# Two DRAM buffers for the split query/key parts, with fewer SP waits around the stack loads in both attention phases

A Trainium2 kernel in raw Bass, reviewed for correctness before it was run.

## The reference

~~~python
import numpy as np
import jax
import jax.numpy as jnp
def _softmax(x, axis=-1):
    return jax.nn.softmax(x, axis=axis)
def _gelu(x):
    return jax.nn.gelu(x, approximate=True)
def _silu(x):
    return jax.nn.silu(x)
def _sigmoid(x):
    return jax.nn.sigmoid(x)
def _layernorm(x, axis=-1, eps=1e-05):
    m = jnp.mean(x, axis=axis, keepdims=True)
    v = jnp.var(x, axis=axis, keepdims=True)
    return (x - m) / jnp.sqrt(v + eps)
def _scatter_add(tgt, idx, src, axis=0):
    return tgt.at[idx].add(src)
def _segment_sum(src, seg, n):
    return jax.ops.segment_sum(src, seg, n)
kernel_name = 'mk_hybrid_d1_jaxref_r8_34f014'
def setup_inputs(seed: int=0):
    np.random.seed(seed)
    _w = jnp.asarray
    def _L0_attn_a_setup():
        import jax, jax.numpy as jnp
        import numpy as np
        D_MODEL = 128
        N_HEADS = 16
        HEAD_DIM = D_MODEL // N_HEADS
        ROPE_BASE = 10000.0
        def _rope(q, k):
            S, Dh = (q.shape[1], q.shape[-1])
            inv_freq = 1.0 / ROPE_BASE ** (jnp.arange(0, Dh, 2, dtype=jnp.float32) / Dh)
            t = jnp.arange(S, dtype=jnp.float32)
            freqs = jnp.outer(t, inv_freq)
            emb = jnp.concatenate([freqs, freqs], axis=-1)
            cos = jnp.cos(emb)[None, :, None, :]
            sin = jnp.sin(emb)[None, :, None, :]
            def rotate_half(v):
                v1, v2 = (v[..., :Dh // 2], v[..., Dh // 2:])
                return jnp.concatenate([-v2, v1], axis=-1)
            return (q * cos + rotate_half(q) * sin, k * cos + rotate_half(k) * sin)
        key = jax.random.key(seed)
        ks = jax.random.split(key, 5)
        B, S = (1, 512)
        scale = 1.0 / np.sqrt(D_MODEL)
        x = jax.random.normal(ks[0], (B, S, D_MODEL), dtype=jnp.float32)
        Wq = jax.random.normal(ks[1], (D_MODEL, D_MODEL), dtype=jnp.float32) * scale
        Wk = jax.random.normal(ks[2], (D_MODEL, D_MODEL), dtype=jnp.float32) * scale
        Wv = jax.random.normal(ks[3], (D_MODEL, D_MODEL), dtype=jnp.float32) * scale
        Wo = jax.random.normal(ks[4], (D_MODEL, D_MODEL), dtype=jnp.float32) * scale
        return {'x': x, 'Wq': Wq, 'Wk': Wk, 'Wv': Wv, 'Wo': Wo}
    _L0_attn_a_in = _L0_attn_a_setup()
    def _L0_attn_b_setup():
        import jax, jax.numpy as jnp
        import numpy as np
        D_MODEL = 128
        D_QK = 128
        NUM_HEADS = 16
        HEAD_DIM = D_QK // NUM_HEADS
        V_DIM = D_MODEL // NUM_HEADS
        B, S = (2, 256)
        key = jax.random.key(seed)
        ks = jax.random.split(key, 9)
        sc = 0.02
        return {'x': jax.random.normal(ks[0], (B, S, D_MODEL), dtype=jnp.float32), 'Wqk': jax.random.normal(ks[1], (D_MODEL, 2 * D_QK), dtype=jnp.float32) * sc, 'bqk': jax.random.normal(ks[2], (2 * D_QK,), dtype=jnp.float32) * sc, 'Wv': jax.random.normal(ks[3], (D_MODEL, D_MODEL), dtype=jnp.float32) * sc, 'bv': jax.random.normal(ks[4], (D_MODEL,), dtype=jnp.float32) * sc, 'Wn': jax.random.normal(ks[5], (D_MODEL, NUM_HEADS), dtype=jnp.float32) * sc, 'bn': jax.random.normal(ks[6], (NUM_HEADS,), dtype=jnp.float32) * sc, 'Wo': jax.random.normal(ks[7], (D_MODEL, D_MODEL), dtype=jnp.float32) * sc, 'bo': jax.random.normal(ks[8], (D_MODEL,), dtype=jnp.float32) * sc}
    _L0_attn_b_in = _L0_attn_b_setup()
    def _L0_ffn_setup():
        import jax, jax.numpy as jnp
        import numpy as np
        D = 128
        H = 512
        E = 64
        K = 3
        B, S = (2, 256)
        C = 64
        key = jax.random.key(seed)
        ks = jax.random.split(key, 6)
        s = 0.02
        return {'x': jax.random.normal(ks[0], (B, S, D), jnp.float32), 'gate_w': jax.random.normal(ks[1], (D, E), jnp.float32) * s, 'gate_b': jnp.zeros((E,), jnp.float32), 'w1': jax.random.normal(ks[2], (E, D, H), jnp.float32) * s, 'b1': jnp.zeros((E, H), jnp.float32), 'w2': jax.random.normal(ks[3], (E, H, D), jnp.float32) * s, 'b2': jnp.zeros((E, D), jnp.float32)}
    _L0_ffn_in = _L0_ffn_setup()
    _d = {'L0_attn_a_x': _L0_attn_a_in['x'], 'L0_attn_a_Wq': _L0_attn_a_in['Wq'], 'L0_attn_a_Wk': _L0_attn_a_in['Wk'], 'L0_attn_a_Wv': _L0_attn_a_in['Wv'], 'L0_attn_a_Wo': _L0_attn_a_in['Wo'], 'L0_attn_b_Wqk': _L0_attn_b_in['Wqk'], 'L0_attn_b_bqk': _L0_attn_b_in['bqk'], 'L0_attn_b_Wv': _L0_attn_b_in['Wv'], 'L0_attn_b_bv': _L0_attn_b_in['bv'], 'L0_attn_b_Wn': _L0_attn_b_in['Wn'], 'L0_attn_b_bn': _L0_attn_b_in['bn'], 'L0_attn_b_Wo': _L0_attn_b_in['Wo'], 'L0_attn_b_bo': _L0_attn_b_in['bo'], 'L0_ffn_gate_w': _L0_ffn_in['gate_w'], 'L0_ffn_gate_b': _L0_ffn_in['gate_b'], 'L0_ffn_w1': _L0_ffn_in['w1'], 'L0_ffn_b1': _L0_ffn_in['b1'], 'L0_ffn_w2': _L0_ffn_in['w2'], 'L0_ffn_b2': _L0_ffn_in['b2']}
    _x0 = _d['L0_attn_a_x']
    _d['L0_attn_a_x'] = jax.random.normal(jax.random.fold_in(jax.random.key(seed), 1), (8, 512, 128), dtype=_x0.dtype)
    del _x0
    return _d
def reference(L0_attn_a_x, L0_attn_a_Wq, L0_attn_a_Wk, L0_attn_a_Wv, L0_attn_a_Wo, L0_attn_b_Wqk, L0_attn_b_bqk, L0_attn_b_Wv, L0_attn_b_bv, L0_attn_b_Wn, L0_attn_b_bn, L0_attn_b_Wo, L0_attn_b_bo, L0_ffn_gate_w, L0_ffn_gate_b, L0_ffn_w1, L0_ffn_b1, L0_ffn_w2, L0_ffn_b2):
    def _L0_attn_a_ref(x, Wq, Wk, Wv, Wo):
        import jax, jax.numpy as jnp
        import numpy as np
        D_MODEL = 128
        N_HEADS = 16
        HEAD_DIM = D_MODEL // N_HEADS
        ROPE_BASE = 10000.0
        def _rope(q, k):
            S, Dh = (q.shape[1], q.shape[-1])
            inv_freq = 1.0 / ROPE_BASE ** (jnp.arange(0, Dh, 2, dtype=jnp.float32) / Dh)
            t = jnp.arange(S, dtype=jnp.float32)
            freqs = jnp.outer(t, inv_freq)
            emb = jnp.concatenate([freqs, freqs], axis=-1)
            cos = jnp.cos(emb)[None, :, None, :]
            sin = jnp.sin(emb)[None, :, None, :]
            def rotate_half(v):
                v1, v2 = (v[..., :Dh // 2], v[..., Dh // 2:])
                return jnp.concatenate([-v2, v1], axis=-1)
            return (q * cos + rotate_half(q) * sin, k * cos + rotate_half(k) * sin)
        B, S, _ = x.shape
        H, Dh = (N_HEADS, HEAD_DIM)
        q = (x @ Wq.T).reshape(B, S, H, Dh)
        k = (x @ Wk.T).reshape(B, S, H, Dh)
        v = (x @ Wv.T).reshape(B, S, H, Dh)
        q, k = _rope(q, k)
        scale = 1.0 / np.sqrt(Dh)
        scores = jnp.einsum('bqhd,bkhd->bhqk', q, k) * scale
        causal = jnp.triu(jnp.ones((S, S), dtype=bool), k=1)
        scores = jnp.where(causal, -jnp.inf, scores)
        attn = jax.nn.softmax(scores, axis=-1)
        out = jnp.einsum('bhqk,bkhd->bqhd', attn, v).reshape(B, S, H * Dh)
        return out @ Wo.T
    def _L0_attn_b_ref(x, Wqk, bqk, Wv, bv, Wn, bn, Wo, bo):
        import jax, jax.numpy as jnp
        import numpy as np
        D_MODEL = 128
        D_QK = 128
        NUM_HEADS = 16
        HEAD_DIM = D_QK // NUM_HEADS
        V_DIM = D_MODEL // NUM_HEADS
        B, S = (2, 256)
        b, s, _ = x.shape
        qk = x @ Wqk + bqk
        v = x @ Wv + bv
        n = x @ Wn + bn
        qk = qk.reshape(b, s, 2, NUM_HEADS, HEAD_DIM)
        q, k = (qk[:, :, 0], qk[:, :, 1])
        v = v.reshape(b, s, NUM_HEADS, V_DIM)
        scores = jnp.einsum('bthd,bshd->bhts', q, k)
        mask = jnp.tril(jnp.ones((s, s), dtype=scores.dtype))
        n_exp = jnp.exp(jnp.transpose(n, (0, 2, 1)))
        attn = scores * mask / n_exp[:, :, :, None]
        ctx = jnp.einsum('bhts,bshd->bthd', attn, v)
        ctx = ctx.reshape(b, s, D_MODEL)
        return ctx @ Wo + bo
    def _L0_ffn_ref(x, gate_w, gate_b, w1, b1, w2, b2):
        import jax, jax.numpy as jnp
        import numpy as np
        D = 128
        H = 512
        E = 64
        K = 3
        B, S = (2, 256)
        C = 64
        xf = x.reshape(-1, D)
        T = xf.shape[0]
        logits = xf @ gate_w + gate_b
        top_l, top_i = jax.lax.top_k(logits, K)
        gates = jax.nn.softmax(top_l, axis=-1)
        fe = top_i.reshape(-1)
        fg = gates.reshape(-1)
        tok = jnp.repeat(jnp.arange(T), K)
        oh = jax.nn.one_hot(fe, E, dtype=jnp.int32)
        pos = (jnp.cumsum(oh, axis=0) * oh).sum(-1) - 1
        valid = pos < C
        buf = jnp.zeros((E, C, D), x.dtype).at[fe, pos].set(xf[tok], mode='drop')
        h = jax.nn.gelu(jnp.einsum('ecd,edh->ech', buf, w1) + b1[:, None, :], approximate=False)
        y = jnp.einsum('ech,ehd->ecd', h, w2) + b2[:, None, :]
        rows = y[fe, jnp.minimum(pos, C - 1)] * (fg * valid.astype(x.dtype))[:, None]
        out = jnp.zeros_like(xf).at[tok].add(rows)
        return out.reshape(x.shape)
    x = L0_attn_a_x
    x = x + _L0_attn_a_ref(_layernorm(x, axis=-1), L0_attn_a_Wq, L0_attn_a_Wk, L0_attn_a_Wv, L0_attn_a_Wo)
    x = x + _L0_ffn_ref(_layernorm(x, axis=-1), L0_ffn_gate_w, L0_ffn_gate_b, L0_ffn_w1, L0_ffn_b1, L0_ffn_w2, L0_ffn_b2)
    x = x + _L0_attn_b_ref(_layernorm(x, axis=-1), L0_attn_b_Wqk, L0_attn_b_bqk, L0_attn_b_Wv, L0_attn_b_bv, L0_attn_b_Wn, L0_attn_b_bn, L0_attn_b_Wo, L0_attn_b_bo)
    x = x + _L0_ffn_ref(_layernorm(x, axis=-1), L0_ffn_gate_w, L0_ffn_gate_b, L0_ffn_w1, L0_ffn_b1, L0_ffn_w2, L0_ffn_b2)
    return x
_drawn_inputs = setup_inputs
def setup_inputs(seed=0):
    import zlib
    import numpy as np
    out = dict(_drawn_inputs(seed))
    spreads = {'L0_ffn_gate_b': (0.0, 0.1), 'L0_ffn_b1': (0.0, 0.517), 'L0_ffn_b2': (0.0, 0.1)}
    factors = {'L0_attn_b_bn': 8.0}
    for name, (base, spread) in spreads.items():
        noise = np.random.default_rng([zlib.crc32(name.encode()), seed]).standard_normal(out[name].shape)
        drawn = base * np.exp(spread * noise) if base else spread * noise
        out[name] = jnp.asarray(drawn.astype(out[name].dtype))
    for name, factor in factors.items():
        out[name] = (out[name] * factor).astype(out[name].dtype)
    return out
~~~

## The kernel before

This version passed the check below.

Parts that the change does not touch are left out, as marked.

~~~python
from contextlib import ExitStack
import concourse.bass as bass
from concourse import mybir
F32 = mybir.dt.float32
BF16 = mybir.dt.bfloat16
U32 = mybir.dt.uint32
ALU = mybir.AluOpType
ACT = mybir.ActivationFunctionType
AX = mybir.AxisListType
P = 128
B, S, D = 8, 512, 128
H, DH = 16, 8
TB = S // P
NT = B * TB
E, HID, CAP, K = 64, 512, 64, 3
HC = HID // P
PAIRS = E // 2
RING = 8
BLOCK = 4
EPS = 1e-5
SCALE = 1.0 / DH ** 0.5
NEG = -1e30
NPARTS = 3
Q_ROWS = (0, 0, 1, 1, 0, 2)
K_ROWS = (0, 1, 0, 1, 2, 0)
KR = len(Q_ROWS) * DH
KM = KR + 2
UNITS = 20
BANKS = 40
HG = 8
QG = 4
GROUPS = H // QG
OUT_OF_RANGE = 8192.0
KEY_BANKS = ([[(h, 0, 0, 512)] for h in range(QG)] + [[(h, 1, 0, 384), (h, 3, 384, 128)] for h in range(QG)]
             + [[(h, 2, 0, 256), (h + 1, 2, 256, 256)] for h in (0, 2)])
QUERY_BANKS = [[(0, 3, 0, 512)], [(0, 0, 0, 128), (0, 2, 128, 384)], [(1, 3, 0, 512)],
               [(1, 0, 0, 128), (1, 2, 128, 384)], [(0, 1, 0, 256), (1, 1, 256, 256)]]
GROUP_UNITS = UNITS // GROUPS
PV_STEPS = ((1, (0,)), (3, (1, 3)), (4, (2,)))
PV_OF_UNIT = (1, 1, 2, 2, 3)
# ... lines 41 to 45 left out
A_ORDER = (("den", 0, 3), ("mt1", 1, 2), ("xt", 2, 0), ("q", 3, 0), ("qr", 4, 0), ("out", 5, 3), ("wo", 6, 3),
           ("k", 7, 0), ("kr", 8, 0), ("v", 9, 0), ("xt2", 10, 3), ("mt0", 12, 1), ("lg", 13, 3), ("pos", 16, 3))
C_ORDER = (("ctx", 0, 2), ("xt", 1, 0), ("wo", 2, 2), ("n", 3, 0), ("q", 4, 0), ("k", 5, 0), ("xt2", 7, 2),
           ("lg", 9, 2), ("pos", 12, 2))
C_KV, C_ST = 6, 7
# ... lines 51 to 68 left out
def place_of(h):
    return 64 * (h // HG), h % HG
def wait(eng, sem, count):
    if not isinstance(count, int) or count > 0:
        eng.wait_ge(sem, count)
def over_batches(eng, stages, body, chain=None, per=0):
    first = stages + stages % 2
    turns = (B - first) // 2
# ... lines 77 to 89 left out
def step_before(order, it, on, name):
# ... lines 91 to 93 left out
            return order[m], it
    for o in reversed(order):
        if not isinstance(it, int) or 0 <= it - 1 - o[2] < B:
            return o, it - 1
    return None
def over_pairs(eng, turn):
    for p in range(4):
        turn(p, p % RING, p % 2, True, p >= 1, p >= 2)
    turns = (PAIRS - 4) // RING
    with eng.Fori(0, turns) as i:
        for j in range(RING):
            turn(i * RING + (4 + j), (4 + j) % RING, j % 2, True, True, True)
    for p in range(4 + turns * RING, PAIRS + 2):
        turn(p, p % RING, p % 2, p < PAIRS, p <= PAIRS, True)
def flat(ap):
    return ap.rearrange("p a n -> p (a n)")
def build(nc, x, Wq, Wk, Wv, Wo, Wqk, bqk, bWv, bv, Wn, bn, bWo, bo, gate_w, gate_b, w1, b1, w2, b2,
          cosT, sinT, out):
    ctx = ExitStack()
    with ctx:
        def sb(name, shape, dt=F32):
            return ctx.enter_context(nc.sbuf_tensor(name, shape, dt))
        def sem(name):
            return ctx.enter_context(nc.semaphore(name))
        parts_d = [nc.dram_tensor(f"parts_{n}", (NPARTS, P, S), BF16, kind="Internal").ap() for n in "qk"]
        bucket_d = nc.dram_tensor("bucket", (E * CAP, D), F32, kind="Internal").ap()
        y_d = [nc.dram_tensor(f"expert_out_{n}", (E * CAP, D), F32, kind="Internal").ap() for n in range(2)]
        ident = sb("ident", [P, P])
        ident_b = sb("ident_b", [P, P], BF16)
        mask_q = sb("mask_q", [P, P], BF16)
        mask_k = sb("mask_k", [P, P], BF16)
        keep_k = sb("keep_k", [P, P])
        same_head = sb("same_head", [P, P])
        before = sb("before", [P, P], BF16)
        ones_b = sb("ones_b", [P, P], BF16)
        expert_no = sb("expert_no", [P, E])
        minus_half = sb("minus_half", [P, NT])
        zero1 = sb("zero1", [P, 1])
        pool_scratch, dve_scratch = sb("pool_scratch", [P, 96], BF16), sb("dve_scratch", [P, 96], BF16)
        pool_columns, dve_columns = iter(range(96)), iter(range(96))
        cossin = sb("cossin", [P, 2, S])
        wT = sb("wT", [P, 6, P])
        wq2_s = sb("wq2_s", [P, P])
        wkv_s = sb("wkv_s", [P, 2 * P])
        wn_s = sb("wn_s", [P, P])
        wo2_s = sb("wo2_s", [P, P])
        wn_in = sb("wn_in", [P, H])
        bq_s = sb("bq_s", [P, 2])
        bn_s = sb("bn_s", [P, 2])
# ... lines 143 to 162 left out
        xnT = sb("xnT", [P, S])
        rope = [sb(f"rope_{n}", [P, 2, S]) for n in "qk"]
        parts = [sb(f"parts_{n}s", [P, NPARTS, S], BF16) for n in "qk"]
        v_s = sb("v_s", [P, TB, P])
        sel_o = sb("sel_o", [P, 32])
        sel_d = sb("sel_d", [P, 32])
        bmax = sb("bmax", [P, BANKS * 4])
        negm = sb("negm", [P, 2, TB, HG])
        mbuf = sb("mbuf", [P, S])
        mparts = mbuf[0:HG, :].bitcast(BF16).rearrange("p (a s) -> p a s", a=2)
        o_s = sb("o_s", [P, GROUPS, S])
        den_s = sb("den_s", [P, S])
# ... lines 175 to 214 left out
        hpre = probs[:, 0:1, :].rearrange("p b (q a c n) -> p (b q) a c n", q=2, a=2, c=HC)
        hact = probs[:, 1:2, :].rearrange("p b (q a c n) -> p (b q) a c n", q=2, a=2, c=HC)
        y_s = probs[:, 2, 0:2 * D].rearrange("p (q d) -> p q d", q=2)
        bank = ctx.enter_context(nc.psum_tensor("bank", [P, 8, 512], F32))
        SC = bank[:, 0:4, :]
        MX = bank[:, 4:6, :]
        O = bank[:, 6, :]
        X = bank[:, 7, :]
        Xt = X.rearrange("p (t n) -> p t n", t=TB)
        consts_dma, x_dma, w_dma, bias_dma, zero_dma = map(sem, ("consts_dma", "x_dma", "w_dma", "bias_dma", "zero_dma"))
        consts_ready, zeros_ready = sem("consts_ready"), sem("zeros_ready")
        wT_full, wT_copied, weights_ready = sem("wT_full"), sem("wT_copied"), sem("weights_ready")
        var1_ready, pow1_ready, ln1_ready = sem("var1_ready"), sem("pow1_ready"), sem("ln1_ready")
        dve_chain, pool_chain = sem("dve_chain"), sem("pool_chain")
        def sems(n, *names):
            return {s: sem(f"{s}_{n}") for s in names}
        both = ("xn_ready", "xt_full", "xnT_ready", "proj_full", "split_ready", "parts_written",
                "vpad_ready", "score_full", "probs_ready", "pv_done", "o_copied", "wo_full", "residual_ready")
        sa = sems("a", *both, "rope_ready", "v_ready", "max_full", "max_done", "negm_ready", "mt_full", "high_ready",
                  "mparts_ready", "mrows_loaded", "den_full", "den_read", "recip_ready", "out_full", "attn_ready")
        sc_ = sems("c", *both, "nexp_ready", "q_ready", "k_ready", "high_ready", "kv_full", "kvn_ready", "state_full",
                   "state_ready", "row_u_ready", "vext_cleared", "var_ready", "pow_ready", "ctx_full", "ctx_ready")
        for s_, n in ((sa, "a"), (sc_, "c")):
            s_["stack_loaded"] = [sem(f"stack_loaded_{n}_{t}") for t in range(2)]
        def routing_sems(n):
            return {s: sem(f"{s}_{n}") for s in (
                "rvar_ready", "rpow_ready", "xn2_ready", "xt2_full", "xn2T_ready", "logit_full",
                "topd_ready", "tope_ready", "chosen_ready", "pos_full", "pos_read", "slot_ready",
                "scattered")}
        def expert_sems(n):
            return {s: sem(f"{s}_{n}") for s in (
                "xbt_full", "xbt_ready", "h_full", "hpre_ready", "h_ready", "y_full", "y_ready")} | {
                "y_stored": [sem(f"y_stored_{n}_{j}") for j in range(2)],
                "landed": [sem(f"landed_{n}_{r}") for r in range(RING)],
                "block_landed": [sem(f"block_landed_{n}_{z}") for z in range(RING // BLOCK)]}
        ra, rc, eb, ed = routing_sems("a"), routing_sems("c"), expert_sems("b"), expert_sems("d")
        final_rows, final_ready, out_stored = map(sem, ("final_rows", "final_ready", "out_stored"))
        rows_gathered, final_gathered = ([sem(f"{s}_{j}") for j in range(2)] for s in ("rows_gathered", "final_gathered"))
        GATHER = TB * K * 16
        x_v = x.rearrange("b (t p) d -> p (b t) d", p=P)
        out_v = out.rearrange("b (t p) d -> p (b t) d", p=P)
        w1_v = w1.rearrange("e d h -> d e h")
        w2_v = w2.rearrange("e (p c) d -> p e c d", c=HC)
        b2_v = b2.rearrange("(q t) d -> t q d", t=2)
        bucket_v = bucket_d.rearrange("(q p) d -> p q d", p=P)
        A_READERS = {"den": (sa["den_read"], 1, 1), "mt1": (sa["mparts_ready"], 2, 2), "xt": (sa["xnT_ready"], 1, 1),
                     "q": (sa["rope_ready"], 4, 1), "qr": (sa["rope_ready"], 4, 2), "out": (sa["attn_ready"], 1, 1),
                     "wo": (sa["residual_ready"], 1, 1), "k": (sa["rope_ready"], 4, 3), "kr": (sa["rope_ready"], 4, 4),
                     "v": (sa["v_ready"], 1, 1), "xt2": (ra["xn2T_ready"], 1, 1), "mt0": (sa["mparts_ready"], 2, 1),
                     "lg": (ra["chosen_ready"], 1, 1), "pos": (ra["pos_read"], 1, 1)}
        C_READERS = {"ctx": (sc_["ctx_ready"], 1, 1), "xt": (sc_["xnT_ready"], 1, 1), "wo": (sc_["residual_ready"], 1, 1),
                     "n": (sc_["nexp_ready"], 1, 1), "q": (sc_["q_ready"], 1, 1), "k": (sc_["k_ready"], 1, 1),
                     "xt2": (rc["xn2T_ready"], 1, 1), "lg": (rc["chosen_ready"], 1, 1), "pos": (rc["pos_read"], 1, 1)}
        PAIR_DMAS = 2
        BLOCK_DMAS = 3
        MROW_DMAS = 2 * HG
        STACK_DMAS = 2 * len(Q_ROWS)
        BIAS_DMAS = 2 + DH + 4 + 1
        ZERO_DMAS = E * CAP * D // P // 1024
# ... lines 274 to 278 left out
        def _(sp):
            for dst, src in ((w_in[:, 0, :], Wq), (w_in[:, 1, :], Wk), (w_in[:, 2, :], Wv), (w_in[:, 3, :], Wo)):
                sp.dma_start(dst, src).then_inc(w_dma, 16)
            sp.dma_start(xres[:, :, :], x_v).then_inc(x_dma, 16)
            for dst, src in ((cossin[:, 0, :], cosT), (cossin[:, 1, :], sinT), (wq2_s[:, :], Wqk[:, 0:P]),
                             (wkv_s[:, 0:P], Wqk[:, P:2 * P]), (wkv_s[:, P:2 * P], bWv), (wo2_s[:, :], bWo),
                             (wn_in[:, :], Wn), (gate_ws[:, :], gate_w)):
                sp.dma_start(dst, src).then_inc(consts_dma, 16)
            for t in range(2):
                sp.dma_start(bq_s[:, t:t + 1], bqk[t * P:(t + 1) * P].rearrange("(p o) -> p o", o=1)).then_inc(bias_dma, 16)
            for j in range(DH):
                sp.dma_start(bn_s[j:P:DH, 0:1], bn.rearrange("(h o) -> h o", o=1)).then_inc(bias_dma, 16)
            for dst, src in ((bkv_s[:, 0:P], bqk[P:2 * P]), (bkv_s[:, P:2 * P], bv), (bo_s[:, :], bo),
                             (gate_bs[:, :], gate_b)):
                sp.dma_start(dst, src.unsqueeze(0).to_broadcast([P, src.shape[0]])).then_inc(bias_dma, 16)
            sp.dma_start(b1_s[:, :, :], b1.rearrange("e (p c) -> p e c", c=HC)).then_inc(bias_dma, 16)
            sp.wait_ge(zeros_ready, 1)
            zero_rows = E * CAP // ZERO_DMAS
            for n in range(ZERO_DMAS):
                sp.dma_start(bucket_d[n * zero_rows:(n + 1) * zero_rows, :].rearrange("(p r) d -> p (r d)", p=P),
                             probs[:, 0, :]).then_inc(zero_dma, 16)
            def load_weights(e, q, r):
                sp.dma_start(w1_s[r], w1_v[:, bass.ds(q * 2, 2), :]).then_inc(e["landed"][r], 16)
                sp.dma_start(w2_s[r], w2_v[:, bass.ds(q * 2, 2), :, :]).then_inc(e["landed"][r], 16)
            def load_block(e, q, z):
                at = slice(z * BLOCK, (z + 1) * BLOCK)
                sp.dma_start(xb_s[:, at, :], bucket_v[:, bass.ds(q, BLOCK), :]).then_inc(e["block_landed"][z], 16)
                for t in range(2):
                    sp.dma_start(b2_s[CAP * t:CAP * (t + 1), at, :], b2_v[t][bass.ds(q, BLOCK), :].unsqueeze(0)
                                 .to_broadcast([CAP, BLOCK, D])).then_inc(e["block_landed"][z], 16)
            def store_y(e, q, r, yd):
                sp.wait_ge(e["y_ready"], q + 1)
                sp.dma_start(yd[bass.ds(q * P, P), :], y_s[:, r % 2, :]).then_inc(e["y_stored"][r % 2], 16)
            def write_parts(s, b, n):
                sp.wait_ge(s["split_ready"], b * 2 + n + 1)
                sp.dma_start(parts_d[n].rearrange("g p s -> p g s"), parts[n][:, :, :]).then_inc(s["parts_written"], 16)
            def load_stacks(s, par, t):
                for n, rows_ in enumerate((Q_ROWS, K_ROWS)):
                    src = parts_d[n].rearrange("g (t a d) s -> g t d a s", t=2, d=DH)
                    for g, part in enumerate(rows_):
                        at = 64 * t + DH * g
                        sp.dma_start((qstk, kstk)[n][par][at:at + DH, :, :], src[part, t]) \
                            .then_inc(s["stack_loaded"][t], 16)
            def maxima_rows(b, par, half):
                sp.wait_ge(sa["mparts_ready"], b * 2 + half + 1)
                for j in range(HG):
                    for part in range(2):
                        p0, col = place_of(HG * half + j)
                        sp.dma_start(qstk[par][p0 + KR + part:p0 + KR + part + 1, col, :],
                                     mparts[j:j + 1, part, :]).then_inc(sa["mrows_loaded"], 16)
            def a_body(it, par, on):
                a, b, c = it, it - 1, it - 2
                if on[1]:
                    wait(sp, sa["score_full"], (b - 1) * UNITS)
                    load_stacks(sa, 1 - par, 1)
                if on[2]:
                    maxima_rows(c, par, 1)
                if on[0]:
                    for t in range(2):
                        wait(sp, sa["stack_loaded"][t], a * STACK_DMAS * 16)
                    write_parts(sa, a, 0)
                    write_parts(sa, a, 1)
                    sp.wait_ge(sa["parts_written"], (a + 1) * 32)
                if on[1]:
                    maxima_rows(b, 1 - par, 0)
                if on[0]:
                    wait(sp, sa["score_full"], (a - 2) * UNITS + UNITS // 2)
                    load_stacks(sa, par, 0)
            def c_body(it, par, on):
                if not on[0]:
                    return
                for t in range(2):
                    wait(sp, sc_["stack_loaded"][t], it * STACK_DMAS * 16)
                write_parts(sc_, it, 0)
                write_parts(sc_, it, 1)
                sp.wait_ge(sc_["parts_written"], (it + 1) * 32)
                wait(sp, sc_["score_full"], (it - 1) * H)
                for t in range(2):
                    load_stacks(sc_, par, t)
            def expert_phase(e, attention, stacks_free, buckets_ready, yd):
                for q in range(RING // 2):
                    load_weights(e, q, q)
                attention()
                sp.wait_ge(*stacks_free)
                for q in range(RING // 2, RING):
                    load_weights(e, q, q)
                sp.wait_ge(*buckets_ready)
                for z in range(RING // BLOCK):
                    load_block(e, z * BLOCK, z)
                with sp.Fori(0, PAIRS // RING - 1) as i:
                    for r in range(RING):
                        q = i * RING + r
                        store_y(e, q, r, yd)
                        load_weights(e, q + RING, r)
                        if r % BLOCK == BLOCK - 1:
                            load_block(e, q + (RING - BLOCK + 1), r // BLOCK)
                for q in range(PAIRS - RING, PAIRS):
                    store_y(e, q, q % RING, yd)
                for j in range(2):
                    sp.wait_ge(e["y_stored"][j], PAIRS // 2 * 16)
            expert_phase(eb, lambda: over_batches(sp, 4, a_body), (sa["score_full"], B * UNITS),
                         (ra["scattered"], B * TB * K * 16), y_d[0])
            expert_phase(ed, lambda: over_batches(sp, 3, c_body), (sc_["score_full"], B * H),
                         (rc["scattered"], B * TB * K * 16), y_d[1])
            with sp.Fori(0, B) as b:
# ... lines 384 to 387 left out
        def _(pool):
# ... lines 389 to 417 left out
            select(keep_k[:, :], [[1, P]], ALU.is_ge, 0.0, cm=-1)
            select(same_head[:, :].rearrange("p (h d) -> p h d", d=DH), [[-DH, H], [0, DH]], ALU.is_ge, 0.0)
            select(same_head[:, :].rearrange("p (h d) -> p h d", d=DH), [[DH, H], [0, DH]], ALU.is_ge, 0.0,
                   base=DH - 1, cm=-1)
            select(before[:, :], [[1, P]], ALU.is_gt, 0.0, cm=-1)
            for t, base in ((sel_o, 0), (sel_d, -DH)):
                select(t[:, :].rearrange("p (j d) -> p j d", d=DH), [[-32, QG], [-1, DH]], ALU.not_equal, 1.0, base=base)
            pool.wait_ge(zero_dma, ZERO_DMAS * 16)
            nc.gpsimd.memset(rnwt[:, :], 0.0).then_inc(consts_ready, 1)
            pool.wait_ge(var1_ready, 1)
            nc.gpsimd.tensor_tensor(rstd1[:, :], var1[:, :], minus_half[:, :], ALU.pow).then_inc(pow1_ready, 1)
            def split(n, s, b):
                high, src = parts[n][:, 0, :], rope[n][:, 0, :]
                wait(pool, s["parts_written"], b * 32)
                pool.wait_ge(s["rope_ready"], b * 4 + 2 * n + 2)
                nc.gpsimd.tensor_tensor(high, rope[n][:, 0, :], rope[n][:, 1, :], ALU.add)
                link(nc.gpsimd.tensor_tensor(src, rope[n][:, 0, :], rope[n][:, 1, :], ALU.add))
                split_rest(n, s, src)
            def split_rest(n, s, src):
                high, mid, low = (parts[n][:, j, :] for j in range(NPARTS))
                rest = rope[n][:, 1, :]
                nc.gpsimd.tensor_tensor(mid, src, high, ALU.subtract)
                link(nc.gpsimd.tensor_tensor(rest, src, high, ALU.subtract))
                nc.gpsimd.tensor_tensor(low, rest, mid, ALU.subtract).then_inc(s["split_ready"], 1)
            def fence():
# ... lines 443 to 447 left out
            def scatter(r, d):
                pool.wait_ge(r["slot_ready"], d + 1)
                fence()
                for t in range(TB):
                    for k in range(K):
                        j = t * K + k
                        nc.gpsimd.indirect_dma_start(
                            bucket_d[:, :], bass.IndirectOffsetOnAxis(ap=slot_u[:, j:j + 1], axis=0),
                            xn2[:, t, :], None, bounds_check=E * CAP - 1, oob_is_err=False).then_inc(r["scattered"], 16)
            def gather(src_d, ready, gathered, b, par):
                link.settle()
                pool.wait_ge(ready, b + 1)
                link.mark(fence())
                for j in range(TB * K):
                    nc.gpsimd.indirect_dma_start(
                        yrows[par][:, j, :], None, src_d[:, :],
                        bass.IndirectOffsetOnAxis(ap=row_u[par][:, j:j + 1], axis=0),
                        bounds_check=E * CAP - 1, oob_is_err=False).then_inc(gathered[par], 16)
            def a_body(it, par, on):
                a, b, d = it, it - 1, it - 3
                if on[1]:
                    pool.wait_ge(sa["v_ready"], b + 1)
                    wait(pool, sa["pv_done"], (b - 1) * len(PV_STEPS) * GROUPS)
                    fence()
                    nc.gpsimd.tensor_copy(vext[1 - par][:, :, :, 0:DH], v_s[:, :, :].rearrange("p t (h d) -> p t h d", d=DH)) \
                        .then_inc(sa["vpad_ready"], 1)
                if on[0]:
# ... lines 475 to 489 left out
            def c_body(it, par, on):
# ... lines 491 to 495 left out
                if on[0]:
                    gather(y_d[0], sc_["row_u_ready"], rows_gathered, b + 1, 1 - par)
                    for n, src in ((0, qs[par]), (1, rope[1][:, 0, :])):
                        pool.wait_ge(sc_["high_ready"], b * 2 + n + 1)
                        split_rest(n, sc_, src)
                if on[2]:
                    scatter(rc, d)
# ... lines 503 to 512 left out
        def _(act):
# ... lines 514 to 516 left out
            nc.scalar.activation(wT[:, 4:6, :], Xt[:, 2:4, :], ACT.Copy).then_inc(wT_copied, 1)
            def evacuate(dst, src, full, count_, done):
                act.wait_ge(full, count_)
                nc.scalar.activation(dst, src, ACT.Copy).then_inc(done, 1)
            def take_out(s, n, steps, g, reads):
                act.wait_ge(s["pv_done"], steps)
# ... lines 523 to 529 left out
            def a_body(it, par, on):
                a, b, c, d = it, it - 1, it - 2, it - 3
                steps = {u: (name, stage) for name, u, stage in A_ORDER}
                for u in range(UNITS):
                    g, j = divmod(u, GROUP_UNITS)
                    if on[2]:
                        act.wait_ge(sa["score_full"], c * UNITS + u + 1)
                        wait(act, sa["pv_done"], (c * GROUPS + g - 1) * len(PV_STEPS) + PV_OF_UNIT[j])
                        nc.scalar.activation(probs[:, j, :].rearrange("p (a n) -> p a n", a=2),
                                             SC[:, 2 * (u % 2):2 * (u % 2) + 2, :], ACT.Exp, scale=SCALE) \
                            .then_inc(sa["probs_ready"], 1)
                        if g and j == 1:
                            take_out(sa, c * GROUPS + g - 1, (c * GROUPS + g) * len(PV_STEPS), g - 1,
                                     (sa["out_full"], c))
# ... lines 544 to 549 left out
                    if name in ("mt1", "mt0"):
                        n = c * 2 + 1 if name == "mt1" else b * 2
                        act.wait_ge(sa["mt_full"], n + 1)
                        wait(act, sa["mrows_loaded"], n * MROW_DMAS * 16)
                        nc.scalar.activation(mparts[:, 0, :], X[0:HG, :], ACT.Copy).then_inc(sa["high_ready"], 1)
                    if name == "xt":
                        evacuate(xnT[:, :], X, sa["xt_full"], a + 1, sa["xnT_ready"])
# ... lines 557 to 578 left out
            def c_body(it, par, on):
                b, c, d = it, it - 1, it - 2
                steps = {u: (name, stage) for name, u, stage in C_ORDER}
                for u in range(H):
# ... lines 583 to 598 left out
                    if name == "k":
                        wait(act, sc_["parts_written"], b * 32)
                        act.wait_ge(sc_["q_ready"], b + 1)
                        nc.scalar.activation(parts[0][:, 0, :], qs[par], ACT.Copy).then_inc(sc_["high_ready"], 1)
                        act.wait_ge(sc_["proj_full"], b * 3 + 3)
                        nc.scalar.activation(rope[1][:, 0, :], X, ACT.Identity, bias=bq_s[:, 1:2]) \
                            .then_inc(sc_["k_ready"], 1)
                        act.wait_ge(sc_["k_ready"], b + 1)
                        nc.scalar.activation(parts[1][:, 0, :], rope[1][:, 0, :], ACT.Copy).then_inc(sc_["high_ready"], 1)
                    if name == "xt2":
                        transposed_again(rc, d)
# ... lines 610 to 616 left out
        def _(dve):
# ... lines 618 to 631 left out
            link(last)
            ts(var1[:, :], stat1[:, :, 1], EPS, None, ALU.add).then_inc(var1_ready, 1)
            dve.wait_ge(wT_copied, 1)
            for n in (0, 2):
# ... lines 636 to 642 left out
            nc.vector.tensor_copy(wn_s[:, :].rearrange("p (h d) -> p h d", d=DH),
                                  wn_in[:, :].unsqueeze(2).to_broadcast([P, H, DH])).then_inc(weights_ready, 1)
            dve.wait_ge(pow1_ready, 1)
            dve.wait_ge(consts_ready, 1)
# ... lines 647 to 720 left out
            def maxima(it, u):
                for k in (2 * u, 2 * u + 1):
                    dve.wait_ge(sa["max_full"], it * BANKS + k + 1)
                    nc.vector.tensor_reduce(bmax[:, 4 * k:4 * k + 4], MX[:, k % 2, :].rearrange("p (j n) -> p j n", n=P),
                                            AX.X, ALU.max).then_inc(sa["max_done"], 1)
            def join_maxima(it, half):
                dve.wait_ge(sa["max_done"], it * BANKS + 20 * (half + 1))
                wait(dve, sa["mt_full"], it * 2 + half)
                v = bmax[:, 80 * half:80 * half + 80].rearrange("p (r c) -> p r c", c=20)
                wide = v[:, :, 0:16].rearrange("p r (h c) -> p r h c", c=8)
# ... lines 731 to 734 left out
                last.then_inc(sa["negm_ready"], 1)
            def split_maxima(it, half):
                dve.wait_ge(sa["mt_full"], it * 2 + half + 1)
                dve.wait_ge(sa["high_ready"], it * 2 + half + 1)
                tt(mparts[:, 1, :], X[0:HG, :], mparts[:, 0, :], ALU.subtract).then_inc(sa["mparts_ready"], 1)
            def a_body(it, par, on):
                a, b, c, d = it, it - 1, it - 2, it - 3
# ... lines 742 to 819 left out
            def mask_scores(c, u):
                dve.wait_ge(sc_["score_full"], c * H + u + 1)
                wait(dve, sc_["pv_done"], c * GROUPS + u // QG - 1)
                tt(masked(u).rearrange("p (t n) -> p t n", n=P), SC[:, u % 2, :].rearrange("p (t n) -> p t n", n=P),
# ... lines 824 to 892 left out
        def _(pe):
# ... lines 894 to 900 left out
            pe.wait_ge(weights_ready, 1)
            def turn_tiles(src, ready, full, b):
                pe.wait_ge(ready, b + 1)
                for t in range(TB):
                    last = nc.tensor.transpose(Xt[:, t, :], src[:, t, :], ident[:, :])
                last.then_inc(full, 1)
            def project(s, w):
# ... lines 908 to 921 left out
            def scores(dst, left, right, head0, segments, rows_, mask, query_major):
                for n, (h, i, at, cols) in enumerate(segments):
                    p0, col = place_of(head0 + h)
                    lhs = left[p0:p0 + rows_, col, P * i:P * (i + 1)]
                    rhs = right[p0:p0 + rows_, col, 0:cols] if query_major else right[p0:p0 + rows_, col, P * i:S]
                    mm(dst[:, at:at + cols], lhs, rhs, start=(n == 0), stop=False, skip_group_check=True)
                diag = [at + cols - P if query_major else at for _, _, at, cols in segments]
                for a in diag:
                    last = mm(dst[:, a:a + P], ident_b[:, :], mask[:, :], start=False, stop=(a == diag[-1]),
# ... lines 931 to 938 left out
            def select_heads(sel, full, d):
                for g in range(GROUPS):
                    last = mm(X[32 * g:32 * g + 32, :], sel[:, :], o_s[:, g, :], start=True, stop=True)
                if full:
                    last.then_inc(full, 1)
            def turn_maxima(b, half):
                pe.wait_ge(sa["negm_ready"], b * 2 + half + 1)
                for q in range(TB):
                    last = nc.tensor.transpose(X[0:HG, q * P:(q + 1) * P], negm[:, half, q, :], ident[:, :])
                last.then_inc(sa["mt_full"], 1)
            def a_body(it, par, on):
                a, b, c, d = it, it - 1, it - 2, it - 3
                steps = {u: (name, stage) for name, u, stage in A_ORDER}
                def products(g, n):
# ... lines 953 to 958 left out
                    for i in blocks:
                        for j in range(QG):
                            k, half, at = key_place(j, i)
                            at += 512 * half
                            last = mm(O[32 * j:32 * j + 32, P * i:S], vext[par][:, i, QG * g + j, :],
                                      probs[:, k, at:at + S - P * i], start=(i == 0), stop=(i == 2),
                                      skip_group_check=True)
                    last.then_inc(sa["pv_done"], 1)
                for u in range(UNITS):
                    g, j = divmod(u, GROUP_UNITS)
                    if on[2]:
# ... lines 970 to 972 left out
                        for n in range(2):
                            last = scores(SC[:, 2 * (u % 2) + n, :], kstk[par], qstk[par], QG * g, KEY_BANKS[2 * j + n],
                                          KM, mask_k, False)
                        last.then_inc(sa["score_full"], 1)
                    name, stage = steps.get(u, (None, 0))
                    if name and on[stage]:
                        if name == "den":
                            pe.wait_ge(sa["o_copied"], (d + 1) * GROUPS)
# ... lines 981 to 1007 left out
                    if on[1]:
                        if u in (0, UNITS // 2):
                            pe.wait_ge(sa["stack_loaded"][u > 0], (b + 1) * STACK_DMAS * 16)
                        for k in (2 * u, 2 * u + 1):
                            wait(pe, sa["max_done"], b * BANKS + k - 1)
                            scores(MX[:, k % 2, :], qstk[1 - par], kstk[1 - par], 2 * (k // 5), QUERY_BANKS[k % 5], KR,
                                   mask_q, True).then_inc(sa["max_full"], 1)
                    if on[2]:
                        if j == 0 and g:
                            products(g - 1, 2)
                        if j == 2:
# ... lines 1019 to 1043 left out
                        rq = (r - 2) % RING
                        pe.wait_ge(e["h_ready"], p - 1)
                        wait(pe, e["y_ready"], p - 3)
                        for t_ in range(2):
                            for c in range(HC):
                                last = mm(bank[CAP * t_:CAP * (t_ + 1), 4 + par, 0:D], hact[:, par, t_, c, :],
                                          w2_s[rq][:, t_, c, :], start=(c == 0), stop=(c == HC - 1))
                        last.then_inc(e["y_full"], 1)
                over_pairs(pe, turn)
            expert_phase(eb)
            def c_body(it, par, on):
                b, c, d = it, it - 1, it - 2
                steps = {u: (name, stage) for name, u, stage in C_ORDER}
                def products(g):
                    pe.wait_ge(sc_["probs_ready"], c * H + QG * g + QG)
                    wait(pe, sc_["o_copied"], c * GROUPS + g)
                    for t in range(TB):
                        for j in range(QG):
                            last = mm(O[32 * j:32 * j + 32, t * P:(t + 1) * P], vext[1 - par][:, t, QG * g + j, :],
                                      masked(QG * g + j)[:, t * P:(t + 1) * P], start=(t == 0), stop=(t == TB - 1),
                                      skip_group_check=True)
                    last.then_inc(sc_["pv_done"], 1)
                for u in range(H):
                    if on[1]:
                        if u % HG == 0:
                            pe.wait_ge(sc_["stack_loaded"][u // HG], (c + 1) * STACK_DMAS * 16)
                        wait(pe, sc_["probs_ready"], c * H + u - 1)
                        p0, col = place_of(u)
                        for t in range(TB):
                            last = mm(SC[:, u % 2, t * P:(t + 1) * P],
                                      kstk[1 - par][p0:p0 + KR, col, t * P:(t + 1) * P],
                                      qstk[1 - par][p0:p0 + KR, col, t * P:(t + 1) * P], start=True, stop=True)
                        last.then_inc(sc_["score_full"], 1)
                    name, stage = steps.get(u, (None, 0))
                    if name and on[stage]:
                        if name == "ctx":
                            pe.wait_ge(sc_["o_copied"], (d + 1) * GROUPS)
                        claim(C_ORDER, C_READERS, it, on, name)
                        if name == "ctx":
                            select_heads(sel_o, None, d)
                            pe.wait_ge(sc_["state_ready"], (d + 1) * (TB - 1))
                            for t in range(1, TB):
                                last = mm(X[:, t * P:(t + 1) * P], stm[par][:, t - 1, :], qs[par][:, t * P:(t + 1) * P],
                                          start=False, stop=(t == TB - 1), skip_group_check=True)
                            last.then_inc(sc_["ctx_full"], 1)
                        if name == "xt":
                            turn_tiles(xn, sc_["xn_ready"], sc_["xt_full"], b)
                        if name == "n":
                            pe.wait_ge(sc_["xnT_ready"], b + 1)
                            project(sc_, wn_s[:, :])
# ... lines 1094 to 1105 left out
                        if name == "pos":
                            positions(rc, d)
                    if on[0] and u == C_KV:
                        wait(pe, sc_["kvn_ready"], b)
                        for t in range(TB):
                            last = mm(SC[:, 2 + t // 2, (t % 2) * 256:(t % 2) * 256 + 256], xnT[:, t * P:(t + 1) * P],
                                      wkv_s[:, :], start=True, stop=True)
                        last.then_inc(sc_["kv_full"], 1)
                    if on[0] and C_ST <= u < C_ST + TB - 1:
                        j = u - C_ST
                        pe.wait_ge(sc_["kvn_ready"], b + 1)
                        wait(pe, sc_["state_ready"], b * 3 + j)
                        mm(MX[:, 0, 0:P].rearrange("p (h d) -> p h d", d=DH), kn[:, j, :], vext[par][:, j, :, 0:DH],
                           start=(j == 0), stop=True, skip_group_check=True).then_inc(sc_["state_full"], 1)
                    if on[1] and u % QG == 0 and u:
                        products(u // QG - 1)
                if on[1]:
# ... lines 1123 to 1125 left out
_INS = ["L0_attn_a_x", "L0_attn_a_Wq", "L0_attn_a_Wk", "L0_attn_a_Wv", "L0_attn_a_Wo", "L0_attn_b_Wqk",
        "L0_attn_b_bqk", "L0_attn_b_Wv", "L0_attn_b_bv", "L0_attn_b_Wn", "L0_attn_b_bn", "L0_attn_b_Wo",
        "L0_attn_b_bo", "L0_ffn_gate_w", "L0_ffn_gate_b", "L0_ffn_w1", "L0_ffn_b1", "L0_ffn_w2", "L0_ffn_b2"]
def rotary_tables():
    import numpy as np
    inv = (1.0 / np.float32(10000.0) ** (np.arange(0, DH, 2, dtype=np.float32) / np.float32(DH))).astype(np.float32)
    f = np.outer(np.arange(S, dtype=np.float32), inv).astype(np.float32)
    cos, sin = np.cos(f).T, np.sin(f).T
    return (np.ascontiguousarray(np.tile(np.concatenate([cos, cos]), (H, 1)), dtype=np.float32),
            np.ascontiguousarray(np.tile(np.concatenate([-sin, sin]), (H, 1)), dtype=np.float32))
def kernel(**inputs):
# ... lines 1137 to 1142 left out
    args = [nc.dram_tensor(name, a.shape, mybir.dt.from_np(a.dtype), kind="ExternalInput").ap()
            for name, a in arrays.items()]
    args.append(nc.dram_tensor("out", (B, S, D), F32, kind="ExternalOutput").ap())
# ... lines 1146 to 1148 left out
~~~

## The change

The split q/k parts go through DRAM on their way into the stacked SBUF layouts. Each batch parity now has its own DRAM pair, so writing one batch's parts need not wait for the previous batch's stack loads. In the first attention phase the wait for the parts write moves behind most of the maxima-row DMAs, so their issue overlaps the write. In the second phase both stack halves count on one semaphore that PE awaits once per batch, and the SP waits that the split chain already implies are dropped.

~~~diff
--- before.py
+++ after.py
@@ -114,9 +114,10 @@
         def sb(name, shape, dt=F32):
             return ctx.enter_context(nc.sbuf_tensor(name, shape, dt))
         def sem(name):
             return ctx.enter_context(nc.semaphore(name))
-        parts_d = [nc.dram_tensor(f"parts_{n}", (NPARTS, P, S), BF16, kind="Internal").ap() for n in "qk"]
+        parts_d = [[nc.dram_tensor(f"parts_{n}{par}", (NPARTS, P, S), BF16, kind="Internal").ap() for n in "qk"]
+                   for par in range(2)]
         bucket_d = nc.dram_tensor("bucket", (E * CAP, D), F32, kind="Internal").ap()
         y_d = [nc.dram_tensor(f"expert_out_{n}", (E * CAP, D), F32, kind="Internal").ap() for n in range(2)]
         ident = sb("ident", [P, P])
         ident_b = sb("ident_b", [P, P], BF16)
@@ -235,8 +236,9 @@
         sc_ = sems("c", *both, "nexp_ready", "q_ready", "k_ready", "high_ready", "kv_full", "kvn_ready", "state_full",
                    "state_ready", "row_u_ready", "vext_cleared", "var_ready", "pow_ready", "ctx_full", "ctx_ready")
         for s_, n in ((sa, "a"), (sc_, "c")):
             s_["stack_loaded"] = [sem(f"stack_loaded_{n}_{t}") for t in range(2)]
+        sc_["stack_loaded"][1] = sc_["stack_loaded"][0]
         def routing_sems(n):
             return {s: sem(f"{s}_{n}") for s in (
                 "rvar_ready", "rpow_ready", "xn2_ready", "xt2_full", "xn2T_ready", "logit_full",
                 "topd_ready", "tope_ready", "chosen_ready", "pos_full", "pos_read", "slot_ready",
@@ -308,22 +310,24 @@
                                  .to_broadcast([CAP, BLOCK, D])).then_inc(e["block_landed"][z], 16)
             def store_y(e, q, r, yd):
                 sp.wait_ge(e["y_ready"], q + 1)
                 sp.dma_start(yd[bass.ds(q * P, P), :], y_s[:, r % 2, :]).then_inc(e["y_stored"][r % 2], 16)
-            def write_parts(s, b, n):
+            def write_parts(s, b, par, n):
                 sp.wait_ge(s["split_ready"], b * 2 + n + 1)
-                sp.dma_start(parts_d[n].rearrange("g p s -> p g s"), parts[n][:, :, :]).then_inc(s["parts_written"], 16)
+                sp.dma_start(parts_d[par][n].rearrange("g p s -> p g s"), parts[n][:, :, :]).then_inc(s["parts_written"], 16)
             def load_stacks(s, par, t):
                 for n, rows_ in enumerate((Q_ROWS, K_ROWS)):
-                    src = parts_d[n].rearrange("g (t a d) s -> g t d a s", t=2, d=DH)
+                    src = parts_d[par][n].rearrange("g (t a d) s -> g t d a s", t=2, d=DH)
                     for g, part in enumerate(rows_):
                         at = 64 * t + DH * g
                         sp.dma_start((qstk, kstk)[n][par][at:at + DH, :, :], src[part, t]) \
                             .then_inc(s["stack_loaded"][t], 16)
-            def maxima_rows(b, par, half):
+            def maxima_rows(b, par, half, parts_of=None):
                 sp.wait_ge(sa["mparts_ready"], b * 2 + half + 1)
                 for j in range(HG):
                     for part in range(2):
+                        if (j, part) == (HG - 1, 1) and parts_of is not None:
+                            sp.wait_ge(sa["parts_written"], (parts_of + 1) * 32)
                         p0, col = place_of(HG * half + j)
                         sp.dma_start(qstk[par][p0 + KR + part:p0 + KR + part + 1, col, :],
                                      mparts[j:j + 1, part, :]).then_inc(sa["mrows_loaded"], 16)
             def a_body(it, par, on):
@@ -333,27 +337,23 @@
                     load_stacks(sa, 1 - par, 1)
                 if on[2]:
                     maxima_rows(c, par, 1)
                 if on[0]:
-                    for t in range(2):
-                        wait(sp, sa["stack_loaded"][t], a * STACK_DMAS * 16)
-                    write_parts(sa, a, 0)
-                    write_parts(sa, a, 1)
+                    write_parts(sa, a, par, 0)
+                    write_parts(sa, a, par, 1)
+                if on[1]:
+                    maxima_rows(b, 1 - par, 0, a if on[0] else None)
+                elif on[0]:
                     sp.wait_ge(sa["parts_written"], (a + 1) * 32)
-                if on[1]:
-                    maxima_rows(b, 1 - par, 0)
                 if on[0]:
                     wait(sp, sa["score_full"], (a - 2) * UNITS + UNITS // 2)
                     load_stacks(sa, par, 0)
             def c_body(it, par, on):
                 if not on[0]:
                     return
-                for t in range(2):
-                    wait(sp, sc_["stack_loaded"][t], it * STACK_DMAS * 16)
-                write_parts(sc_, it, 0)
-                write_parts(sc_, it, 1)
+                write_parts(sc_, it, par, 0)
+                write_parts(sc_, it, par, 1)
                 sp.wait_ge(sc_["parts_written"], (it + 1) * 32)
-                wait(sp, sc_["score_full"], (it - 1) * H)
                 for t in range(2):
                     load_stacks(sc_, par, t)
             def expert_phase(e, attention, stacks_free, buckets_ready, yd):
                 for q in range(RING // 2):
@@ -1064,10 +1064,10 @@
                                       skip_group_check=True)
                     last.then_inc(sc_["pv_done"], 1)
                 for u in range(H):
                     if on[1]:
-                        if u % HG == 0:
-                            pe.wait_ge(sc_["stack_loaded"][u // HG], (c + 1) * STACK_DMAS * 16)
+                        if u == 0:
+                            pe.wait_ge(sc_["stack_loaded"][0], (c + 1) * 2 * STACK_DMAS * 16)
                         wait(pe, sc_["probs_ready"], c * H + u - 1)
                         p0, col = place_of(u)
                         for t in range(TB):
                             last = mm(SC[:, u % 2, t * P:(t + 1) * P],
~~~

## The check

The check is the build for the chip, then a run in the instruction-level simulator with its race detector on. The run must end, and the outputs must be finite and agree with the reference within bounds. The ways it can end:

A. it passes
B. a data race: two accesses to the same memory (SBUF, PSUM or DRAM) that nothing orders, a PSUM bank conflict among them
C. a semaphore race: a wait that different increments can meet, or an increment or clear that is not ordered with a wait and can change what the wait sees
D. deadlock or hang: instructions wait on each other for ever, whether the build finds the cycle, the simulator stops, or the run times out
E. NaN or inf turns up in an output or on the way
F. wrong values: finite, but they differ from the reference by more than the check allows
G. a read of memory that was never written or still holds another tile's data, or an access out of bounds
H. the build refuses the kernel: no space, an operand or instruction that the hardware rules do not allow, or a check of the builder such as low-precision accumulation
I. the chip stops the program with an error

## The review, before the run

**DRAM reuse, phase A.** `write_parts(sa, a, par, n)` overwrites what batch a-2 used. Batch a-2's half 0 was loaded at trip a-2 and its half 1 at the start of trip a-1, where `1 - par` selects the right parity.
- The wait on `stack_loaded` is gone, so another chain must show that those loads landed.
- At trip a-1, SP ran `maxima_rows(b, 1 - par, 0, ...)` with b = a-2, which waits `mparts_ready >= 2b+1`. DVE's `split_maxima` gives that after `mt_full`, which comes from PE's `mt0` step at u = 12.
- PE passed the `stack_loaded[1]` wait at u = 10 and the `stack_loaded[0]` wait at u = 0 of that same trip, so both halves have landed.
- This also holds at a = 2, where `wait(sp, score_full, (b - 1) * UNITS)` has count 0 and is skipped.

**Semaphore `stack_loaded`, phase A.** PE waits for (b+1)*192 on each half.
- Batch b+1's half 0 is issued at trip b+1 after `maxima_rows(b, ..., 0)`. Its half 1 is issued at trip b+2, later still.
- Both follow PE's passing of the waits for batch b, so a later batch's increments cannot fill an earlier threshold. For batch 0, the u = 10 before u = 12 order is what closes this.

**Moved `parts_written` wait.** With `on[1]` and `on[0]` it stands before the DMA (j, part) = (7, 1), which is always reached because HG = 8. At trip 0 the `elif on[0]` supplies it. At trip 8 `parts_of` is None and nothing was written. Every `load_stacks(sa, par, 0)` still follows (a+1)*32, and half 1 comes one trip later. The write is issued before SP blocks on `mparts_ready`, as before, so no cycle appears.

**Phase C, dropped `score_full` wait.** This is the place that deserves the least trust. `load_stacks(sc_, par, t)` overwrites `qstk[par]` and `kstk[par]`, last read by the scores of batch it-2 on PE's trip it-1.
- SP now has only `split_ready >= it*2+2`. Pool's second `split_rest` waits `high_ready >= b*2+2`.
- ACT gives that in step `k` after `proj_full >= b*3+3`, which PE raises at trip it, u = 5.
- All sixteen score units of trip it-1 precede that in PE order, and the Trainium skill's TensorE page says matmuls start and complete in program order. The removed wait was implied.

**Phase C, merged semaphore.** One batch is now 24 DMAs, 384 counts. PE waits `(c + 1) * 2 * STACK_DMAS * 16` at u = 0 of trip c+1.
- Batch c+1's loads need its splits, hence PE's u = 5 of trip c+1, after that wait. The two batches' increments never mix.
- The u = 8 wait for half 1 is not needed, since the total covers both halves.
- Waiting for half 1 eight units earlier cannot deadlock. SP issues both halves at trip c, and neither needs PE's trip c+1.
- The final value is 3072, below the 4096 that `mrows_loaded` already reaches.

**DRAM reuse, phase C.** Batch it-2's loads landed before PE's trip it-1, u = 0. The q split depends on PE's trip it, u = 4, and the k split on u = 5. Both are later.

**Phase boundaries.** SP waits `score_full >= B * UNITS` before C, so `parts_d` and the stacks are free of A's reads. It waits B * H before loading the second half of the ring after C. Trips 0 and 1 of C had no effective `score_full` wait in the old version either.

**SBUF `parts`.** Pool and ACT still wait `parts_written` at b*32 before rewriting it.

**Indices and build.** The new DRAM names do not collide with the SBUF `parts_qs` and `parts_ks`. Each DRAM buffer is written in full before it is read, and shapes and dtypes are unchanged. The unused `stack_loaded_c_1` is harmless. Both callers of `write_parts` pass the new argument.

**Numerics.** The arithmetic is unchanged.

Chances: A 0.88, B 0.04, C 0.03, D 0.02, E 0.003, F 0.01, G 0.005, H 0.01, I 0.002.

Forecast: A

## The result

The version passed the check.

## An earlier try

An earlier version of this change failed with a semaphore race:

~~~text
SemaphoreRace: SP (I-817) increments semaphore 172:stack_loaded_c_1 from 192 to 208 and is not ordered after PE (I-11755)'s wait for it >= 192, which can be met by SP (I-788) (incremented it to 16), SP (I-789) (incremented it to 32), SP (I-790) (incremented it to 48), SP (I-791) (incremented it to 64), SP (I-792) (incremented it to 80), SP (I-793) (incremented it to 96), SP (I-794) (incremented it to 112), SP (I-795) (incremented it to 128), SP (I-796) (incremented it to 144), SP (I-797) (incremented it to 160), SP (I-798) (incremented it to 176), SP (I-799) (incremented it to 192) and also by SP (I-789) (incremented it to 32), SP (I-790) (incremented it to 48), SP (I-791) (incremented it to 64), SP (I-792) (incremented it to 80), SP (I-793) (incremented it to 96), SP (I-794) (incremented it to 112), SP (I-795) (incremented it to 128), SP (I-796) (incremented it to 144), SP (I-797) (incremented it to 160), SP (I-798) (incremented it to 176), SP (I-799) (incremented it to 192) and this update: on hardware the wait may pass after either.
~~~

From that version to this one:

~~~diff
--- before.py
+++ after.py
@@ -231,18 +231,19 @@
             return {s: sem(f"{s}_{n}") for s in names}
         both = ("xn_ready", "xt_full", "xnT_ready", "proj_full", "split_ready", "parts_written",
                 "vpad_ready", "score_full", "probs_ready", "pv_done", "o_copied", "wo_full", "residual_ready")
         sa = sems("a", *both, "rope_ready", "v_ready", "max_full", "max_done", "negm_ready", "mt_full", "high_ready",
                   "mparts_ready", "mrows_loaded", "den_full", "den_read", "recip_ready", "out_full", "attn_ready")
         sc_ = sems("c", *both, "nexp_ready", "q_ready", "k_ready", "high_ready", "kv_full", "kvn_ready", "state_full",
                    "state_ready", "row_u_ready", "vext_cleared", "var_ready", "pow_ready", "ctx_full", "ctx_ready")
         for s_, n in ((sa, "a"), (sc_, "c")):
             s_["stack_loaded"] = [sem(f"stack_loaded_{n}_{t}") for t in range(2)]
+        sc_["stack_loaded"][1] = sc_["stack_loaded"][0]
         def routing_sems(n):
             return {s: sem(f"{s}_{n}") for s in (
                 "rvar_ready", "rpow_ready", "xn2_ready", "xt2_full", "xn2T_ready", "logit_full",
                 "topd_ready", "tope_ready", "chosen_ready", "pos_full", "pos_read", "slot_ready",
                 "scattered")}
         def expert_sems(n):
             return {s: sem(f"{s}_{n}") for s in (
                 "xbt_full", "xbt_ready", "h_full", "hpre_ready", "h_ready", "y_full", "y_ready")} | {
                 "y_stored": [sem(f"y_stored_{n}_{j}") for j in range(2)],
@@ -1058,20 +1059,20 @@
                     wait(pe, sc_["o_copied"], c * GROUPS + g)
                     for t in range(TB):
                         for j in range(QG):
                             last = mm(O[32 * j:32 * j + 32, t * P:(t + 1) * P], vext[1 - par][:, t, QG * g + j, :],
                                       masked(QG * g + j)[:, t * P:(t + 1) * P], start=(t == 0), stop=(t == TB - 1),
                                       skip_group_check=True)
                     last.then_inc(sc_["pv_done"], 1)
                 for u in range(H):
                     if on[1]:
-                        if u % HG == 0:
-                            pe.wait_ge(sc_["stack_loaded"][u // HG], (c + 1) * STACK_DMAS * 16)
+                        if u == 0:
+                            pe.wait_ge(sc_["stack_loaded"][0], (c + 1) * 2 * STACK_DMAS * 16)
                         wait(pe, sc_["probs_ready"], c * H + u - 1)
                         p0, col = place_of(u)
                         for t in range(TB):
                             last = mm(SC[:, u % 2, t * P:(t + 1) * P],
                                       kstk[1 - par][p0:p0 + KR, col, t * P:(t + 1) * P],
                                       qstk[1 - par][p0:p0 + KR, col, t * P:(t + 1) * P], start=True, stop=True)
                         last.then_inc(sc_["score_full"], 1)
                     name, stage = steps.get(u, (None, 0))
                     if name and on[stage]:
~~~

## Which parts matter

Each of these was run through the same check:

- the change without its part at lines 326 to 326 (from `p0, col = place_of(HG * half + j)`) of the kernel before: failed with a data race ("RaceCondition: Single-core race (core 0) / READ(parts_q1) without proper synchronization with prior op WRITE(parts_q1) that updates parts_written_a to 48, but this READ only waited on parts_written_a >= 32. Both are SDMA packets (numbered per (queue, engine) ring, over the whole run, in the order their producers registered them): prior is packets on HWDGE queue of SP (qSPDynamicHW) engines 0,1,2,3,4,5,6,7,8,9,10,11,12,13,14,15 (#66 on engine 0); current is packets on HWDGE queue of SP (qSPDynamicHW) engines 0,1,2,3,4,5,6,7 (#84 on engine 0): the two DMAs")

## Why

**Phase C stack semaphore.** This was the riskiest part, and the earlier try decides it. That try kept two semaphores, and PE waited for half 1 at u = 8 under `if u % HG == 0:`. SP no longer waited on `stack_loaded` before `write_parts`.

The message can be counted out. STACK_DMAS is 12, so I-788 to I-799 bring `stack_loaded_c_1` to 192, which is batch 0. I-817 takes it to 208, so it is the first half-1 load of batch 1, on SP's trip 1. PE's wait for >= 192 is c = 0, u = 8 of trip 1.

What lets SP issue batch 1's loads is `split_ready` of batch 1. That needs PE's `q` and `k` steps at u = 4 and u = 5 of the same trip, which come before u = 8. So batch 1's increments could join eleven of batch 0's and meet the wait.

The passing version waits once, at `if u == 0:`, for `(c + 1) * 2 * STACK_DMAS * 16`. Both halves count on one semaphore, 24 DMAs or 384 per batch. Batch c+1's loads depend on PE's u = 5 of trip c+1, so no later increment exists until PE has passed the wait. Two separate semaphores, both awaited at u = 0, would have the same order; not run.

**Phase C stack reuse.** SP's `score_full` wait is gone. The load of batch `it` overwrites the parity that PE's scores read on trip it-1. SP's remaining gate is `split_ready`, which comes through Pool's `split_rest`, ACT's `high_ready` and `act.wait_ge(sc_["proj_full"], b * 3 + 3)`. That projection is at u = 5 of PE's trip `it`, after all sixteen score units of trip it-1. The earlier try had dropped this wait too and was stopped over the semaphore; the passing run reports nothing on it.

**Phase A parts read-back.** `load_stacks(sa, par, 0)` reads the DRAM that `write_parts` has just written. On trips 1 to 7 the only wait for that write between them is `sp.wait_ge(sa["parts_written"], (parts_of + 1) * 32)`, before the last maxima-row DMA; the `elif on[0]` branch serves trip 0 only.

The run with that part left out shows it is needed. It failed reading `parts_q1`: the write brings `parts_written_a` to 48, while the read had waited only for 32. Batch 0 contributes 32, so 48 is the q write of batch 1, and 32 is what trip 0 had awaited. Issue order on the same SP queue did not count as order.

**Phase A DRAM reuse.** With two buffers per tensor, batch a overwrites what batch a-2 used. SP's earlier `sp.wait_ge(sa["mparts_ready"], b * 2 + half + 1)` in trip a-1 leads back to PE's `mt0` at u = 12. PE passed both stack waits, u = 0 and u = 10, before that. For the DRAM it is not the sole order, since `maxima_rows(c, par, 1)` in trip a waits for `mt1`, on PE's trip a, before `write_parts`. It matters most for the semaphore of batch 0: at a = 2 the `score_full` count before the half-1 load is 0 and is skipped, so this order is what keeps batch 1's half-1 increments behind PE's u = 10 wait.

**Not settled.** No run removes the second DRAM buffer or restores single waits, so how much of the split is needed is not shown. Parts of the code are left out above, among them `claim` and parts of `step_before` and `over_batches`.

## On a chip

The pass does not measure whether moving and dropping the waits saves time on a chip; nothing shown settles that. For correctness, the Trainium skill's page on DMA says only the full completion count means the data has landed; PE's wait for the sum of all 24 loads, with no later load able to count yet, fits that rule, but no chip run is shown.

## The review in hindsight

The forecast was right. The deciding step was: "Batch c+1's loads need its splits, hence PE's u = 5 of trip c+1, after that wait. The two batches' increments never mix." That is the order the earlier try lacked, when its half-1 wait stood at u = 8.

The moved `parts_written` wait was also checked trip by trip, including trip 0 through the `elif` and trip 8 with None. The run with it left out confirms that the wait is needed.

One small flaw is in the ranking. The review put least trust in the dropped `score_full` wait. Of the merged semaphore it said "The u = 8 wait for half 1 is not needed, since the total covers both halves." It did not add that a separate wait at u = 8 would be unsafe. Its own u = 5 argument shows that, since 5 comes before 8.

## What to carry to other kernels

When a producer's wait on a cumulative semaphore is removed, find the point in the consumer's program that releases the producer's next round. Check whether each consumer wait for the current round on that semaphore comes before that point; where DMAs make the increments, a wait after it can be met by the next round's increments, as the simulator reported for the u = 8 wait.

When a wait for a DMA write is moved, check that every trip still has one before the read-back. Order of issue on the same queue does not order the two: the run without the wait failed, and the Trainium skill's DMA page says the same.
